# Scheduling of the label-chunk sums on the Scalar engine around the end of the unit loop, and the label-ring loads that follow them

A Trainium2 kernel in raw Bass, reviewed for correctness before it was run.

## The reference

~~~python
import numpy as np
import jax
import jax.numpy as jnp
def _softmax(x, axis=-1):
    return jax.nn.softmax(x, axis=axis)
def _gelu(x):
    return jax.nn.gelu(x, approximate=True)
def _silu(x):
    return jax.nn.silu(x)
def _sigmoid(x):
    return jax.nn.sigmoid(x)
def _layernorm(x, axis=-1, eps=1e-05):
    m = jnp.mean(x, axis=axis, keepdims=True)
    v = jnp.var(x, axis=axis, keepdims=True)
    return (x - m) / jnp.sqrt(v + eps)
def _scatter_add(tgt, idx, src, axis=0):
    return tgt.at[idx].add(src)
def _segment_sum(src, seg, n):
    return jax.ops.segment_sum(src, seg, n)
kernel_name = 'mk_rec_standalone_d1_rec_r8_a6d737'
def setup_inputs(seed: int=0):
    np.random.seed(seed)
    _w = jnp.asarray
    def _rec_inputs():
        import jax
        import jax.numpy as jnp
        _rk = jax.random.key(seed)
        r_x = -0.000112629 + 1.00026 * jax.random.normal(jax.random.fold_in(_rk, 1), (1024, 50, 300), jnp.float32)
        r_label_embedding = -1.64977e-06 + 0.999867 * jax.random.normal(jax.random.fold_in(_rk, 2), (1024, 200, 300), jnp.float32)
        return (r_x, r_label_embedding)
    r_x, r_label_embedding = _rec_inputs()
    def _L0_rec_setup():
        import jax, jax.numpy as jnp
        import numpy as np
        E, U, C, T, N, B, K = (300, 300, 4, 8, 50, 512, 200)
        P = E * (E - 1) // 2
        PAD = jnp.float32(-2 ** 32 + 1)
        def _attn_pool(x, mask, w_a, b_a, w_b):
            score = jnp.exp((x @ w_a + b_a) @ w_b)
            score = jnp.where(mask == 0, PAD, score)
            p = jax.nn.softmax(score, axis=1)
            return jnp.einsum('bne,bn->be', x, p[..., 0])
        key = jax.random.key(seed)
        ks = jax.random.split(key, 20)
        s = 0.02
        return {'x': jax.random.normal(ks[0], (B, N, E), jnp.float32), 'label_embedding': jax.random.normal(ks[1], (B, K, U), jnp.float32), 'w1': jax.random.normal(ks[2], (E, T), jnp.float32) * s, 'b1': jnp.zeros((T,), jnp.float32), 'w2': jax.random.normal(ks[3], (T, 1), jnp.float32) * s, 'w3': jax.random.normal(ks[4], (E, T), jnp.float32) * s, 'b3': jnp.zeros((T,), jnp.float32), 'w4': jax.random.normal(ks[5], (T, 1), jnp.float32) * s, 'w5': jax.random.normal(ks[6], (2 * E, E), jnp.float32) * s, 'b5': jnp.zeros((E,), jnp.float32), 'w6': jax.random.normal(ks[7], (E, E), jnp.float32) * s, 'b6': jnp.zeros((E,), jnp.float32), 'w7': jax.random.normal(ks[8], (P, E), jnp.float32) * s, 'b7': jnp.zeros((E,), jnp.float32), 'w8': jax.random.normal(ks[9], (2 * E, U), jnp.float32) * s, 'b8': jnp.zeros((U,), jnp.float32), 'v': jax.random.uniform(ks[10], (E, C), jnp.float32)}
    _L0_rec_all = _L0_rec_setup()
    _L0_rec_in = {k: v for k, v in _L0_rec_all.items() if k in ('w1', 'b1', 'w2', 'w3', 'b3', 'w4', 'w5', 'b5', 'w6', 'b6', 'w7', 'b7', 'w8', 'b8', 'v')}
    del _L0_rec_all
    return {'r_x': r_x, 'r_label_embedding': r_label_embedding, 'L0_rec_w1': _L0_rec_in['w1'], 'L0_rec_b1': _L0_rec_in['b1'], 'L0_rec_w2': _L0_rec_in['w2'], 'L0_rec_w3': _L0_rec_in['w3'], 'L0_rec_b3': _L0_rec_in['b3'], 'L0_rec_w4': _L0_rec_in['w4'], 'L0_rec_w5': _L0_rec_in['w5'], 'L0_rec_b5': _L0_rec_in['b5'], 'L0_rec_w6': _L0_rec_in['w6'], 'L0_rec_b6': _L0_rec_in['b6'], 'L0_rec_w7': _L0_rec_in['w7'], 'L0_rec_b7': _L0_rec_in['b7'], 'L0_rec_w8': _L0_rec_in['w8'], 'L0_rec_b8': _L0_rec_in['b8'], 'L0_rec_v': _L0_rec_in['v']}
def reference(r_x, r_label_embedding, L0_rec_w1, L0_rec_b1, L0_rec_w2, L0_rec_w3, L0_rec_b3, L0_rec_w4, L0_rec_w5, L0_rec_b5, L0_rec_w6, L0_rec_b6, L0_rec_w7, L0_rec_b7, L0_rec_w8, L0_rec_b8, L0_rec_v):
    import jax
    import jax.numpy as jnp
    def _L0_rec_ref(x, label_embedding, w1, b1, w2, w3, b3, w4, w5, b5, w6, b6, w7, b7, w8, b8, v):
        import jax, jax.numpy as jnp
        import numpy as np
        E, U, C, T, N, B, K = (300, 300, 4, 8, 50, 512, 200)
        P = E * (E - 1) // 2
        PAD = jnp.float32(-2 ** 32 + 1)
        def _attn_pool(x, mask, w_a, b_a, w_b):
            score = jnp.exp((x @ w_a + b_a) @ w_b)
            score = jnp.where(mask == 0, PAD, score)
            p = jax.nn.softmax(score, axis=1)
            return jnp.einsum('bne,bn->be', x, p[..., 0])
        mask = jnp.sign(jnp.sum(jnp.abs(x), axis=2))[..., None]
        q1 = _attn_pool(x, mask, w1, b1, w2)
        q2 = _attn_pool(x, mask, w3, b3, w4)
        h = jnp.concatenate([q1, q2], axis=1) @ w5 + b5
        f6 = h @ w6 + b6
        iu, ju = jnp.triu_indices(E, k=1)
        g = (v @ v.T)[iu, ju]
        cross = h[:, iu] * h[:, ju] * g
        f7 = cross @ w7 + b7
        out8 = jnp.concatenate([f6, f7], axis=1) @ w8 + b8
        return jnp.einsum('bu,bku->bk', out8, label_embedding)
    y = _L0_rec_ref(r_x, r_label_embedding, L0_rec_w1, L0_rec_b1, L0_rec_w2, L0_rec_w3, L0_rec_b3, L0_rec_w4, L0_rec_w5, L0_rec_b5, L0_rec_w6, L0_rec_b6, L0_rec_w7, L0_rec_b7, L0_rec_w8, L0_rec_b8, L0_rec_v)
    return y
_drawn_inputs = setup_inputs
def setup_inputs(seed=0):
    import zlib
    import numpy as np
    out = dict(_drawn_inputs(seed))
    spreads = {'L0_rec_b1': (0.0, 0.8),
     'L0_rec_b3': (0.0, 0.8),
     'L0_rec_b5': (0.0, 0.1),
     'L0_rec_b6': (0.0, 0.1),
     'L0_rec_b7': (0.0, 0.1),
     'L0_rec_b8': (0.0, 0.1)}
    factors = {'L0_rec_w1': 8.0, 'L0_rec_w2': 8.0, 'L0_rec_w3': 8.0, 'L0_rec_w4': 8.0}
    for name, (base, spread) in spreads.items():
        noise = np.random.default_rng([zlib.crc32(name.encode()), seed]).standard_normal(out[name].shape)
        drawn = base * np.exp(spread * noise) if base else spread * noise
        out[name] = jnp.asarray(drawn.astype(out[name].dtype))
    for name, factor in factors.items():
        out[name] = (out[name] * factor).astype(out[name].dtype)
    return out
~~~

## The kernel before

This version passed the check below.

Parts that the change does not touch are left out, as marked.

~~~python
from contextlib import ExitStack
import concourse.bass as bass
import numpy as np
from concourse import mybir
F32 = mybir.dt.float32
U32 = mybir.dt.uint32
BF16 = mybir.dt.bfloat16
ALU = mybir.AluOpType
ACT = mybir.ActivationFunctionType
AX = mybir.AxisListType
P = 128
E = 300
PAD = float(-2 ** 32 + 1)
REST = E - 2 * P
FOLD = 8
QUAD = 4
CUSTOM = (2, 2, 2, 2, 1)
NB = 8
LEFTS = ("A32", "A64", "B32", "B64", "B96", "C")
ORDER = (("A", 0), ("A", 1), ("D", 0), ("A", 2), ("own", 0), ("A", 3), ("D", 1), ("A", 4), ("own", 1), ("A", 5),
         ("D", 2), ("A", 6), ("own", 2), ("A", 7), ("own", 3), ("B", 0), ("B", 1), ("own", 4)) + tuple(
             ("B", k) for k in range(2, NB))
# ... lines 23 to 69 left out
                tiles.append(own[sum(CUSTOM[:k]) + j])
            elif kind == "D":
                tiles.append((base[left], 2 * P + 32 + (p + QUAD * k + j) % 12))
            else:
                tiles.append((base[left], "AB".index(kind) * P + (p + QUAD * k + j) % P))
    return np.array([t[0] for t in tiles]), np.array([t[1] for t in tiles])
LAST_ROWS = 50
UNITS, KINDS = unit_table()
BUFS = len(KINDS)
NU = len(UNITS)
SHORT = next(k for k, u in enumerate(UNITS) if KINDS[u[1]] == ("own", 4))
FIRST_USE = [min(k for k, u in enumerate(UNITS) if u[1] == b) for b in range(BUFS)]
LAST_USE = [max(k for k, u in enumerate(UNITS) if u[1] == b) for b in range(BUFS)]
NT = sum(u[3] for u in UNITS)
UNIT_TILE = [sum(u[3] for u in UNITS[:k]) for k in range(NU + 1)]
def rec_kernel(nc, x, label, w13, w24, w5, w6t, w8, bcols, b8, w7p, vleft, vright, out):
    B, N, _ = x.shape
    K = label.shape[1]
    HID = w24.shape[0]
    VC = vleft.shape[1] // NT
    CHUNKS = [(c * P, min(P, E - c * P)) for c in range((E + P - 1) // P)]
    NCH = len(CHUNKS)
    NBT = B // P
    NS = 2 * NBT
    UB = P // FOLD
    M = 2 * UB
    PARTS = P // 2 // UB
    T = N // FOLD
    TT = PARTS * T
    XSLOTS = 9
    LR = 5
    LC = K // LR
    LSLOTS = 17
    ROUNDS = [1 << k for k in range(FOLD.bit_length() - 1)]
    SSLOTS = 3
    CSLOTS = 4
    WSLOTS = 6
    AHEAD = 2
    WCOLS = QUAD * E
    SHIFT = FIRST_USE[KINDS.index(("A", 5))]
    BEGIN = [NU * (b // 2) + SHIFT * (b % 2) for b in range(NBT)]
    BEGIN[-1] += FIRST_USE[KINDS.index(("A", 6))] - SHIFT
    END = [p + NU for p in BEGIN]
    POS = END[-1]
    def live(p):
        return [b for b in range(NBT) if BEGIN[b] <= p < END[b]]
    def live_at(n):
        return live(NU * (n // BUFS) + FIRST_USE[n % BUFS])
    def folded(p):
        n = UNITS[p % NU][3]
        return 0 if len(live(p)) == 2 or n == 1 else min(1 if p >= END[-2] else 2, n - 1)
    BUFFERS = [n for n in range(BUFS * -(-POS // NU)) if
               NU * (n // BUFS) + LAST_USE[n % BUFS] < POS]
    DOTS = [(-34, -27), (-27, -20), (-20, 4), (4, 20), (22, 46), (46, 55), (55, 64), (64, 73), (73, 82), (82, 92),
            (105, 119), (128, 142), (151, 165), (174, 188), (197, 211), (220, 234)]
    START = DOTS[0][0]
    HEADED, POOLED = 2, 1
    ROWS = [[(t // T, t % T, hd) for t in range(TT) for hd in range(2) if s >= HEADED or t // T != POOLED]
            for s in range(NS)]
    PAIRS = [sum(len(rows) // 2 for rows in ROWS[:s]) for s in range(NS + 1)]
    WIDE = 10
    X_SLOT = [n % XSLOTS if n < WIDE * PARTS else XSLOTS - PARTS + n % PARTS for n in range(NS * PARTS)]
    X_BEFORE = [max([k for k in range(n) if X_SLOT[k] == X_SLOT[n]], default=None) for n in range(NS * PARTS)]
    X_COUNT = [X_SLOT[:n + 1].count(X_SLOT[n]) for n in range(NS * PARTS)]
    EXP, MAX, SOFT, WEIGH, POOL, DEN, POOL_OUT, TURN, TURN_OUT, MIX, H_OUT = range(11)
    LATE = (0, 1, 1, 2, 3, 8, 8, 9, 10, 12, 13)
    HEAD = {0: (0, 3, 4, 5, 5, 7, 7, 7, 8, 0, 0), 1: (0, 0, 0, 1, 1, 5, 5, 5, 5, 5, 8)}
    X_FREE = 7
    L_FREE = 7
    STORED = 7
    F7_OUT, F7_TURN, OUT8 = 1, 2, 4
    FOLD_MM, FOLD_OUT = DOTS[0][1], DOTS[1][1] - 2
    SUMS = {0: DOTS[0][1] - 1, 1: DOTS[1][1] - 2}
    G = DOTS[1][1]
    FIRST_W7 = G + 2
    WARM = DOTS[1][1] - 1 + HEAD[1][MIX]
    def at(event, q):
        return [s for s in range(NS) if DOTS[s][1] - 1 + HEAD.get(s, LATE)[event] == q]
    def whole(event, q):
        return [s // 2 for s in at(event, q) if s % 2 == 1]
    def ended(back, q):
        return [b for b in range(NBT) if END[b] - 1 + back == q]
    def by_step(n, s, q):
        a, z = DOTS[s]
        return n * min(max(q + 1 - a, 0), z - a) // (z - a)
    LATER = 11
    EARLY_ROWS = 130
    LABELS_BY = {START - 1: 0}
    for q in range(START, POS):
        done = 0
        for b in range(NBT - 1):
            steps = range(END[b] + LATER, END[b + 1] + LATER if b < NBT - 2 else POS)
            share = [1 if any(a <= k < z for a, z in DOTS) else 2 for k in steps]
            rows = K if b < NBT - 2 else EARLY_ROWS
            done += rows * sum(w for k, w in zip(steps, share) if k <= q) // sum(share)
        LABELS_BY[q] = done
    TAIL_CHUNKS = (NBT * K - LABELS_BY[POS - 1]) // LR
    STOP = POS + TAIL_CHUNKS
    for q in range(POS, STOP):
        LABELS_BY[q] = LABELS_BY[q - 1] + LR
    FIRST_SHARED = NBT * LC - TAIL_CHUNKS
    KIND = ["PDPDV"[(n - FIRST_SHARED) % 5] if n >= FIRST_SHARED else "D" for n in range(NBT * LC)]
    KIND[-2:] = "VD"
    IN_PSUM = NBT - 2
    L_END = [min(q for q in LABELS_BY if LABELS_BY[q] >= (n + 1) * LR) for n in range(NBT * LC)]
    FIRST_LATE = 13
    NARROW = 7
    X_WIDE_DONE, X_DONE = DOTS[WIDE - 1][1] + L_FREE, DOTS[NS - 1][1] + L_FREE
    H_DONE = DOTS[NS - 1][1] + LATE[H_OUT] + 11
    L_WIDE = next(n for n in range(2 * NARROW, NBT * LC, NARROW) if L_END[n - 1 - NARROW] >= X_DONE - 1)
    L_SLOT = [n % NARROW if n < L_WIDE else (n - L_WIDE + NARROW) % LSLOTS for n in range(NBT * LC)]
    L_BEFORE = [max([k for k in range(n) if L_SLOT[k] == L_SLOT[n]], default=None) for n in range(NBT * LC)]
    L_COUNT = [L_SLOT[:n + 1].count(L_SLOT[n]) for n in range(NBT * LC)]
    L_LOAD = []
    for n in range(NBT * LC):
        free = (L_END[L_BEFORE[n]] if L_BEFORE[n] is not None else
                X_WIDE_DONE if n < NARROW else H_DONE if L_SLOT[n] >= FIRST_LATE else X_DONE)
        L_LOAD.append(max([free] + L_LOAD[-1:] + [q + 2 for q in L_LOAD[-3:-2]]))
    assert all(a < z for a, z in zip(L_LOAD, L_END))
    def x_load_step(n):
        s, j = X_BEFORE[n] // PARTS, X_BEFORE[n] % PARTS
        first = DOTS[s][1] + X_FREE if s != 1 else 0
        return first + 4 * j if 0 <= first < SHIFT else first
    def labels_by(q):
        return LABELS_BY[min(q, STOP - 1)]
    def released(n):
        alone = KIND[n] == "D"
        return (l_used if alone else l_summed), sum((KIND[k] == "D") == alone for k in range(n + 1))
    def multiplied(n):
        return (l_product if KIND[n] == "V" else l_product_pool), KIND[:n + 1].count(KIND[n])
    ctx = ExitStack()
    with ctx:
        def sb(name, shape, dt=F32):
            return ctx.enter_context(nc.sbuf_tensor(name, shape, dt))
        def sem(name):
            return ctx.enter_context(nc.semaphore(name))
        def sems(name, n):
            return [sem(f"{name}{k}") for k in range(n)]
        stream = sb("stream", [P, max(XSLOTS * T, FIRST_LATE * LR) * E])
        xring = stream[:, 0:XSLOTS * T * E].rearrange("p (k t e) -> p k t e", k=XSLOTS, t=T)
        early = stream[:, 0:FIRST_LATE * LR * E].rearrange("p (k r e) -> p k r e", k=FIRST_LATE, r=LR)
        stage = sb("stage", [P, (LSLOTS - FIRST_LATE) * LR * E])
        late = stage[:].rearrange("p (k r e) -> p k r e", r=LR, e=E)
        lring = [early[:, k] for k in range(FIRST_LATE)] + [late[:, k] for k in range(LSLOTS - FIRST_LATE)]
        taken = [0]
        def staged(columns):
            taken[0] += columns
            assert taken[0] <= (LSLOTS - FIRST_LATE) * LR * E
            return stage[:, taken[0] - columns:taken[0]]
        wring = sb("wring", [P, WSLOTS, WCOLS])
        sring = sb("sring", [P, SSLOTS, 2, QUAD, P])
        cring = sb("cring", [P, CSLOTS, 2, QUAD, P])
        NAMES = ("A", "B") + LEFTS
        lefts = sb("lefts", [P, (len(NAMES) * 4 + 2) * P])
        hC = sb("hC", [P, 4, P])
        poolT = staged(5 * P).rearrange("p (q l) -> p q l", q=5)
        flat = staged(2 * E).rearrange("p (k e) -> p k e", k=2)
        flat7 = sb("flat7", [P, E])
        f7T = sb("f7T", [P, 2, P])
        wts = staged(TT * 2 * UB).rearrange("p (t h b) -> p t h b", t=TT, h=2)
        out8 = sb("out8", [P, 4, E])
        score = sb("score", [P, 2, K])
        w5sb = staged(5 * E).rearrange("p (q e) -> p q e", q=5)
        w68 = sb("w68", [P, 2, E])
        w8b = sb("w8b", [P, 2, E])
        wlast = sb("wlast", [P, E])
        ubc = sb("ubc", [P, 2, E + 1])
        onehot = sb("onehot", [P, UB])
        both = sb("both", [P, 2, UB])
        headmask = sb("headmask", [P, 2])
        den = sb("den", [P, 2, 2])
        denjunk = sb("denjunk", [P, 2])
        ident = sb("ident", [P, P])
        b8row = sb("b8row", [1, E])
        lastone = sb("lastone", [1, REST + 1])
        bcol = sb("bcol", [P, 3, NCH])
        gcol = sb("gcol", [P, NT])
        small = sb("small", [P, 3, 2, 3 * TT + 3 * PARTS])
        junk = sb("junk", [P, 2, 2, E], BF16)
        absjunk = sb("absjunk", [P, 2, E], BF16)
        absum = sb("absum", [P, 3, TT])
        masked = sb("masked", [P, 3, TT])
        padv = sb("padv", [P, 1])
        tick = sb("tick", [P, 1])
        cspace = cring[:].rearrange("p s h j l -> p (s h j l)")
        w1T = cspace[0:HID, 0:2 * E + 2].rearrange("p (k e) -> p k e", k=2)
        w2sb = sb("w2sb", [HID, 2])
        w2bc = sb("w2bc", [HID, 2, P])
        scratch = wring[:].rearrange("p s c -> p (s c)")
        vl, vr, vp = (scratch[:, k * NT * VC:(k + 1) * NT * VC] for k in range(3))
        last = (WSLOTS - 2) * WCOLS
        w8a, w6T = (scratch[:, last + k * NCH * E:last + k * NCH * E + NCH * (E + k)].rearrange(
            "p (c e) -> p c e", c=NCH) for k in range(2))
        headed = [[lefts[:, 0:T * E], lefts[:, T * E:2 * T * E]],
                  [cspace[:, 0:T * E], sring[:].rearrange("p s h j l -> p (s h j l)")[:, 0:T * E]]]
        headed = [[a.rearrange("p (t e) -> p t e", t=T) for a in of_half] for of_half in headed]
        A_ROWS, B_ROWS = P + 64, P + 96
        C_ROWS, D_ROWS = P + REST - 1, P + 11
        hrows = [nc.dram_tensor(f"hrows{b}", [A_ROWS + B_ROWS + C_ROWS + D_ROWS, P], F32, kind="Internal").ap()
                 for b in range(NBT)]
        A0, B0, C0 = 0, A_ROWS, A_ROWS + B_ROWS
        D0 = C0 + C_ROWS
        bank = [ctx.enter_context(nc.psum_tensor(f"bank{k}", [P, 512], F32)) for k in range(8)]
        acc, pooled, side = bank[0:4], bank[4:6], bank[6:8]
        ups = acc[2:4]
        folds = (acc[0], acc[1], pooled[1])
        setup_in = sem("setup_in")
        v_in = sem("v_in")
        w_in = sem("w_in")
        consts = sem("consts")
        vconsts = sem("vconsts")
        set_mm = sem("set_mm")
        u_ready = sem("u_ready")
        head_product = sem("head_product")
        head_sum = sem("head_sum")
        fold_mm = sem("fold_mm")
        fold_out = sem("fold_out")
        g_ready = sem("g_ready")
        x_in = sems("x_in", XSLOTS)
        l_in = sems("l_in", LSLOTS)
        s_in = sems("s_in", SSLOTS)
        lefta_in = sems("lefta_in", NBT)
        leftb_in = sems("leftb_in", NBT)
        w7_in = sems("w7_in", WSLOTS)
        dots_done = sem("dots_done")
# ... lines 295 to 306 left out
        a_ready = sem("a_ready")
        a_stored = sems("a_stored", NBT)
        bc_stored = sems("bc_stored", NBT)
        d_stored = sems("d_stored", NBT)
        c_ready = sem("c_ready")
        c_used = sem("c_used")
# ... lines 313 to 337 left out
        def _(sp):
# ... lines 339 to 342 left out
            def x_load(n):
                if X_BEFORE[n] is not None:
                    sp.wait_ge(x_used, X_BEFORE[n] // PARTS + 1)
                sp.dma_start(xring[:, X_SLOT[n]], x_v[n]).then_inc(x_in[X_SLOT[n]], 16)
            def l_load(n):
                if L_BEFORE[n] is not None:
                    sp.wait_ge(*released(L_BEFORE[n]))
                elif L_SLOT[n] >= FIRST_LATE:
                    sp.wait_ge(h_ready, NBT)
                else:
                    sp.wait_ge(x_used, WIDE if n < NARROW else NS)
                sp.dma_start(lring[L_SLOT[n]], label_v[n // LC, :, n % LC]).then_inc(l_in[L_SLOT[n]], 16)
            def turned(b, row, pitch, rows, tiles):
                return bass.AP(hrows[b].tensor, row * P, [[P, rows], [pitch * P, tiles], [1, P]])
# ... lines 357 to 369 left out
            def s_load(n):
                kind, own = KINDS[n % BUFS]
                s = s_in[n % SSLOTS]
                for b in live_at(n):
# ... lines 374 to 384 left out
                    for side in range(2):
# ... lines 386 to 399 left out
                        i0 = max(0, 2 * own - 1)
                        for k, (r0, r1) in enumerate(((0, REST), (REST, 2 * REST), (2 * REST, P))):
                            src = turned(b, C0, 0, r1 - r0, ni) if side else turned(b, C0 + 3 * i0 + 1 + k, 3, r1 - r0, ni)
                            sp.dma_start(tiles[r0:r1, j0:j0 + ni, :], src).then_inc(s, 16)
# ... lines 404 to 420 left out
            for q in range(START, STOP):
# ... lines 422 to 433 left out
                if q == 0:
                    for n in range(2, SSLOTS):
                        s_load(n)
                if 0 <= q < POS:
                    for n in BUFFERS:
                        if NU * (n // BUFS) + LAST_USE[n % BUFS] == q and n + SSLOTS in BUFFERS:
                            sp.wait_ge(c_ready, q + 1)
                            s_load(n + SSLOTS)
                    for b in whole(H_OUT, q - STORED):
                        if b >= 1:
                            left_load(b)
                for n in [n for n in range(NBT * LC) if L_LOAD[n] == q]:
                    l_load(n)
            for m in range(IN_PSUM, NBT):
                for alone in (True, False):
                    sp.wait_ge(*released(max(n for n in range((m + 1) * LC) if (KIND[n] == "D") == alone)))
                sp.dma_start(out_v[m], score[:, m % 2, :]).then_inc(last_stored[m % 2], 16)
            for m in range(IN_PSUM, NBT):
                sp.wait_ge(last_stored[m % 2], 16)
        @block.gpsimd
        def _(pool):
# ... lines 455 to 492 left out
            def scores_out(m):
                pool.wait_ge(*released((m + 1) * LC - 1))
                pool.dma_start(out_v[m], score[:, m % 2, :]).then_inc(out_stored[m % 2], 16)
            def products(n):
                m = n // LC
                pool.wait_ge(out8_ready, m + 1)
                pool.wait_ge(l_in[L_SLOT[n]], 16 * L_COUNT[n])
# ... lines 500 to 502 left out
            for q in range(START, STOP):
                for b in whole(H_OUT, q):
                    rows_out(b)
                for m in [m for m in range(IN_PSUM) if L_END[(m + 1) * LC - 1] + 1 == q]:
                    scores_out(m)
                for n in [n for n in range(FIRST_SHARED, NBT * LC) if KIND[n] == "P" and L_END[n] == q]:
                    products(n)
            for b in range(2):
                pool.wait_ge(out_stored[b], 16 * (IN_PSUM // 2))
        @block.tensor
        def _(pe):
# ... lines 514 to 519 left out
            def turn(src):
                dst = side_bank()
                for c, (o, n) in enumerate(CHUNKS):
                    mm = pe.transpose(dst[0:n, c * P:(c + 1) * P], src[:, o:o + n], ident[:])
                mm.then_inc(side_mm, 1)
# ... lines 525 to 540 left out
            def mix(b):
                pe.wait_ge(w_in, 16 * 12)
                pe.wait_ge(side_ev, ops[0])
                dst = side_bank()
                for c, (o, n) in enumerate(CHUNKS):
                    for q in range(5):
                        rows = P if q < 4 else 64 + REST
# ... lines 548 to 550 left out
            def fold_w8():
                pe.wait_ge(w_in, 16 * 12)
                pe.wait_ge(consts, 8)
                for (o, n), dst in zip(CHUNKS, folds):
                    if o + n == E:
                        n += 1
                        pe.matmul(dst[0:n, 0:E], lastone[:], b8row[:], start=True, stop=False)
                    for c, (_, nk) in enumerate(CHUNKS):
                        mm = pe.matmul(dst[0:n, 0:E], w6T[0:nk, c, o:o + n], w8a[0:nk, c, :],
                                       start=(c == 0 and n <= P and o + n <= E), stop=(c == NCH - 1))
                    mm.then_inc(fold_mm, 1)
            def keep_warm():
                for _ in range(15):
                    pe.matmul(acc[3][:, 0:E], ident[:], w5sb[:, 0, :], start=True, stop=True)
            def unit(p):
                _, _, j0, n = UNITS[p % NU]
                for b in live(p):
                    if p == BEGIN[b] and b >= 4:
                        pe.wait_ge(f7_out, b - 3)
                pe.wait_ge(c_ready, p + 1)
# ... lines 571 to 573 left out
                for j in range(n):
                    rows = P if p % NU != SHORT else LAST_ROWS
                    w = wring[0:rows, p % WSLOTS, j * E:(j + 1) * E]
                    for b in live(p):
                        mm = pe.matmul(acc[b % 4][:, 0:E], cring[0:rows, p % CSLOTS, b % 2, j0 + j, :], w,
                                       start=(p == BEGIN[b] and j == 0), stop=(p == END[b] - 1 and j == n - 1))
                mm.then_inc(c_used, 1)
            def out8_all(b):
# ... lines 582 to 597 left out
            for q in range(START, STOP):
                if 0 <= q < POS:
                    unit(q)
                for s in at(POOL, q):
# ... lines 602 to 617 left out
        def _(act):
# ... lines 619 to 654 left out
            def pools_out(s):
                act.wait_ge(den_done, 2 * (s + 1))
                nc.scalar.activation(flat[:, s % 2, :], pooled[s % 2][:, 0:E], ACT.Copy,
                                     scale=den[:, s % 2, 1:2]).then_inc(pool_out, 1)
            def pools_turned(s):
                src, b = side_bank(), s % 2 * (P // 2)
                by_head = [src[:, c * P:(c + 1) * P].rearrange("p (j h u) -> p h j u", h=2, u=UB) for c in range(NCH)]
                to = poolT[:, :, b:b + P // 2].rearrange("p q (j u) -> p q j u", u=UB)
                for c in range(2):
                    cp(to[:, c:4:2], by_head[c])
                act.wait_ge(consts, 2)
                for hd in range(2):
                    ins = cp(to[64 * hd:64 * hd + REST, 4], by_head[2][0:REST, hd])
                ins.then_inc(side_ev, 1)
            def features_out(b):
                src = side_bank()
                act.wait_ge(consts, 8)
                hA = left_of("A", b)
                biased(hA, src[:, 0:P], bcol[:, 0, 0:1]).then_inc(a_ready, 1)
                act.wait_ge(a_ready, b + 1)
                act.dma_start(hrows[b][A0:A0 + P], hA).then_inc(a_stored[b], 16)
                act.dma_start(hrows[b][A0 + P:A0 + A_ROWS], hA[0:A_ROWS - P]).then_inc(a_stored[b], 16)
                biased(left_of("B", b), src[:, P:2 * P], bcol[:, 0, 1:2])
                biased(hC[0:REST, b % 4, :], src[0:REST, 2 * P:3 * P], bcol[0:REST, 0, 2:3]).then_inc(side_ev, 1)
                act.wait_ge(side_ev, ops[0])
                act.sem_inc(h_ready, 1)
            def folded_out():
                act.wait_ge(consts, 8)
                for c, (_, n) in enumerate(CHUNKS):
                    act.wait_ge(fold_mm, c + 1)
                    dst = wlast[0:n + 1, :] if c == 2 else w68[:, c, :]
                    cp(dst, folds[c][0:n + 1 if c == 2 else n, 0:E]).then_inc(fold_out, 1)
            def f7_turned(b):
                src = side_bank()
                for c in range(2):
                    biased(f7T[:, c, :], src[:, c * P:(c + 1) * P], bcol[:, 2, c:c + 1])
                biased(hC[64:64 + REST, b % 4, :], src[0:REST, 2 * P:3 * P], bcol[0:REST, 2, 2:3]).then_inc(side_ev, 1)
            def out8_done(b):
                src = side_bank()
                if b >= IN_PSUM:
                    src = acc[b - IN_PSUM]
                if b >= 4:
                    act.wait_ge(*released((b - 3) * LC - 1))
                cp(out8[:, b % 4, :], src[:, 0:E]).then_inc(side_ev, 1)
                act.wait_ge(side_ev, ops[0])
                act.sem_inc(out8_ready, 1)
            def w7_load(p):
                u = p % NU
                a, z = UNIT_TILE[u] * E, UNIT_TILE[u + 1] * E
                if p >= WSLOTS:
                    act.wait_ge(c_used, p - WSLOTS + 1)
                act.dma_start(wring[:, p % WSLOTS, 0:z - a], w7p[:, a:z]).then_inc(w7_in[p % WSLOTS], 16)
            def w7_scale(p):
                u = p % NU
                first = UNIT_TILE[u]
                act.wait_ge(w7_in[p % WSLOTS], 16 * (p // WSLOTS + 1))
                for t in range(first, UNIT_TILE[u + 1] - folded(p)):
                    w = wring[:, p % WSLOTS, (t - first) * E:(t - first + 1) * E]
                    ins = nc.scalar.activation(w, w, ACT.Copy, scale=gcol[:, t:t + 1])
                ins.then_inc(w7_ready, 1)
            def sums(n):
                m, q0 = n // LC, n % LC * LR
                act.wait_ge(*multiplied(n))
                if m >= 2 and n == next(k for k in range(m * LC, n + 1) if KIND[k] != "D"):
                    act.wait_ge(out_stored[m % 2], 16 * (m // 2))
                for k in range(LR):
                    row = lring[L_SLOT[n]][:, k, :]
                    ins = nc.scalar.activation(row, row, ACT.Copy, accum_out=score[:, m % 2, q0 + k:q0 + k + 1])
                ins.then_inc(l_summed, 1)
            act.wait_ge(u_ready, 2)
            act.dma_start(vl, vleft).then_inc(v_in, 16)
            act.dma_start(vr, vright).then_inc(v_in, 16)
            for q in range(START, STOP):
                for s in range(NS):
                    for r in range(by_step(TT, s, q - 1), by_step(TT, s, q)):
                        absolute(s, r)
                for s in [s for s in SUMS if SUMS[s] == q]:
                    head_sums(s)
                for s in at(EXP, q):
                    exps(s)
                if q == FOLD_OUT:
                    folded_out()
                for s in at(SOFT, q):
                    softexp(s)
                if 0 <= q < POS:
                    if q + WSLOTS - 1 < POS:
                        w7_load(q + WSLOTS - 1)
                    if q + AHEAD < POS:
                        w7_scale(q + AHEAD)
                for s in at(POOL_OUT, q):
                    pools_out(s)
                if q == -1:
                    for p in range(AHEAD):
                        w7_scale(p)
                for b in ended(F7_OUT, q):
                    act.wait_ge(c_used, END[b])
                    cp(flat7[:], acc[b % 4][:, 0:E]).then_inc(f7_out, 1)
                for s in at(TURN_OUT, q):
                    pools_turned(s)
                for b in whole(H_OUT, q):
                    features_out(b)
                for b in ended(F7_TURN, q - 1):
                    f7_turned(b)
                for b in ended(OUT8, q - 1):
                    out8_done(b)
                for n in [n for n in range(FIRST_SHARED, NBT * LC) if KIND[n] != "D" and L_END[n] == q]:
                    sums(n)
        @block.vector
        def _(dve):
            nc.vector.memset(padv[:], PAD).then_inc(vconsts, 1)
            dve.wait_ge(setup_in, 32)
            nc.vector.tensor_copy(w2bc[:], w2sb[:].unsqueeze(2).to_broadcast([HID, 2, P])).then_inc(vconsts, 1)
            for hd in range(2):
                dve.wait_ge(set_mm, hd + 1)
                nc.vector.tensor_copy(ubc[:, hd, :], ups[hd][:, 0:E + 1]).then_inc(u_ready, 1)
            dve.wait_ge(u_ready, 2)
            def masks():
                dve.wait_ge(consts, 4)
                nc.vector.tensor_reduce(onehot[:], ident[:].rearrange("p (u f) -> p u f", f=FOLD), AX.X,
                                        ALU.add).then_inc(vconsts, 1)
                nc.vector.tensor_reduce(headmask[:], ident[:].rearrange("p (j h u) -> p h j u", h=2, u=UB), AX.XY,
                                        ALU.add).then_inc(vconsts, 1)
                dve.wait_ge(vconsts, 4)
                nc.vector.tensor_copy(both[:], onehot[:].unsqueeze(1).to_broadcast([P, 2, UB])).then_inc(vconsts, 1)
            def g_sums():
                dve.wait_ge(g_ready, 1)
                nc.vector.tensor_reduce(gcol[:], vp.rearrange("p (t c) -> p t c", c=VC), AX.X,
                                        ALU.add).then_inc(g_ready, 1)
                dve.wait_ge(g_ready, 2)
            def score_row(s, r):
                c, t, hd = ROWS[s][r]
                n, k = s * PARTS + c, PAIRS[s] + r // 2
                if t == 0 and hd == 0:
                    dve.wait_ge(x_in[X_SLOT[n]], 16 * X_COUNT[n])
                if r % 2 == 0 and k >= 2:
                    dve.wait_ge(dots_done, k - 1)
                ins = nc.vector.scalar_tensor_tensor(
                    out=junk[:, k % 2, r % 2, :], in0=xring[:, X_SLOT[n], t, :], scalar=1.0,
                    in1=(ups[hd] if s < HEADED else ubc[:, hd])[:, 0:E], op0=ALU.mult, op1=ALU.mult, accum_out=dots[s % 3][:, hd, c * T + t:c * T + t + 1])
                if r % 2 == 1:
                    ins.then_inc(dots_done, 1)
            LINKS = 3 + 2 * len(ROUNDS)
            def linked(ins, n, j):
                ins.then_inc(link, 1)
                dve.wait_ge(link, n * LINKS + j)
            def carry():
                nc.vector.memset(tick[:], 0.0)
            def maxima(n):
                k = n % 3
                dve.wait_ge(exp_done, n + 1)
                dve.wait_ge(abs_done, (n + 1) * TT)
                linked(nc.vector.tensor_scalar(masked[:, k, :], absum[:, k, :], 0.0, None, ALU.is_equal), n, 1)
                carry()
                for hd in range(2):
                    ins = nc.vector.copy_predicated(expo[k][:, hd, :], masked[:, k, :].bitcast(U32),
                                                    padv[:].to_broadcast([P, TT]))
                linked(ins, n, 2)
                linked(nc.vector.tensor_reduce(maxi[k], by_part(expo[k]), AX.X, ALU.max), n, 3)
                carry()
                for i, d in enumerate(ROUNDS):
                    linked(nc.vector.stream_shuffle(maxo[k], maxi[k], [q ^ d for q in range(32)]), n, 4 + 2 * i)
                    linked(nc.vector.tensor_tensor(maxi[k], maxi[k], maxo[k], ALU.max), n, 5 + 2 * i)
                nc.vector.tensor_tensor(by_part(expo[k]), by_part(expo[k]),
                                        maxi[k].unsqueeze(3).to_broadcast([P, 2, PARTS, T]),
                                        ALU.subtract).then_inc(max_done, 1)
            def weights(n):
                k = n % 3
                dve.wait_ge(prob_raw, n + 1)
                if n >= 1:
                    dve.wait_ge(x_used, n)
                nc.vector.tensor_tensor(
                    wts, prob[k].rearrange("p h t -> p t h").unsqueeze(3).to_broadcast([P, TT, 2, UB]),
                    onehot[:].unsqueeze(1).unsqueeze(1).to_broadcast([P, TT, 2, UB]), ALU.mult).then_inc(wts_done, 1)
                nc.vector.tensor_reduce(part[k], by_part(prob[k]), AX.X, ALU.add).then_inc(wts_done, 1)
            def denominators(n):
                dve.wait_ge(x_used, n + 1)
                nc.vector.scalar_tensor_tensor(
                    out=denjunk[:], in0=pooled[n % 2][:, E:E + 2], scalar=1.0, in1=headmask[:], op0=ALU.mult,
                    op1=ALU.mult, accum_out=den[:, n % 2, 0:1]).then_inc(den_done, 1)
                dve.wait_ge(den_done, 2 * n + 1)
                nc.vector.reciprocal(den[:, n % 2, 1:2], den[:, n % 2, 0:1]).then_inc(den_done, 1)
            def loads_of(n):
                kind, k = KINDS[n % BUFS]
                return len(live_at(n)) * ((10, 6, 6, 6, 10)[k] if kind == "own" else 1)
            def landed(n):
                return sum(loads_of(k) for k in range(n % SSLOTS, n + 1, SSLOTS))
            def products(p):
                left, buf, j0, n = UNITS[p % NU]
                nb = p // NU * BUFS + buf
                tiles = live(p)
                rows = P if p % NU != SHORT else LAST_ROWS
                for b in tiles:
                    if p == BEGIN[b]:
                        dve.wait_ge(h_ready, b + 1)
                    if p == BEGIN[b] + 2:
                        dve.wait_ge(lefta_in[b], 16 * 2)
                    if p == BEGIN[b] + 4 - b % 2:
                        dve.wait_ge(leftb_in[b], 16 * 4)
                dve.wait_ge(s_in[nb % SSLOTS], 16 * landed(nb))
                if p >= CSLOTS:
                    dve.wait_ge(c_used, p - CSLOTS + 1)
                if len(tiles) == 1:
                    b, whole = tiles[0], n - folded(p)
                    cut = lambda ring, k, j, m: ring[0:rows, k, b % 2, j:j + m, :]
                    one = left_of(left, b)[0:rows] if left != "own" else None
                    for j in range(j0 + whole, j0 + n):
                        t = UNIT_TILE[p % NU] + j - j0
                        nc.vector.scalar_tensor_tensor(
                            out=cut(cring, p % CSLOTS, j, 1)[:, 0],
                            in0=one if one is not None else cut(sring, nb % SSLOTS, j + 2, 1)[:, 0],
                            scalar=gcol[0:rows, t:t + 1], in1=cut(sring, nb % SSLOTS, j, 1)[:, 0],
                            op0=ALU.mult, op1=ALU.mult)
                    in0 = (one.unsqueeze(1).to_broadcast([rows, whole, P]) if one is not None
                           else cut(sring, nb % SSLOTS, 2, whole))
                    nc.vector.tensor_tensor(cut(cring, p % CSLOTS, j0, whole), in0, cut(sring, nb % SSLOTS, j0, whole),
# ... lines 870 to 880 left out
            def label_row(m, k):
                n, r = m * LC + k // LR, k % LR
                user = acc[m - IN_PSUM][:, 0:E] if m >= IN_PSUM else out8[:, m % 4, :]
                if k == 0:
                    dve.wait_ge(out8_ready, m + 1)
                    if m >= 2:
                        dve.wait_ge(out_stored[m % 2], 16 * (m // 2))
                if KIND[n] == "P":
                    return
                if r == 0:
                    dve.wait_ge(l_in[L_SLOT[n]], 16 * L_COUNT[n])
                if KIND[n] == "V":
                    if r == 0:
                        rows = lring[L_SLOT[n]]
# ... lines 895 to 903 left out
            for q in range(START, STOP):
                if 0 <= q < POS:
                    products(q)
                for s in range(NS):
# ... lines 908 to 921 left out
def kernel(**inputs):
# ... lines 923 to 943 left out
    arrays = {
        "x": padded_x,
        "label": given["r_label_embedding"],
        "w13": np.concatenate([par("w1").T, par("b1")[:, None], par("w3").T, par("b3")[:, None]], 1),
        "w24": np.concatenate([par("w2"), par("w4")], 1),
        "w5": par("w5"),
        "w6t": np.concatenate([par("w6").T, par("b6")[:, None]], 1),
        "w8": par("w8"),
        "bcols": np.concatenate([cols(par("b5")), cols(par("b6")), cols(par("b7"))], 1),
# ... lines 953 to 959 left out
    args = [nc.dram_tensor(name, a.shape, mybir.dt.from_np(a.dtype), kind="ExternalInput").ap()
            for name, a in arrays.items()]
    users, labels = given["r_label_embedding"].shape[:2]
    args.append(nc.dram_tensor("scores", (users, labels), F32, kind="ExternalOutput").ap())
# ... lines 964 to 967 left out
~~~

## The change

In the tail, label chunks are shared: some are dotted on the Vector engine alone, others are multiplied on GpSimd or Vector and summed on the Scalar engine. GpSimd can multiply its first chunks well before the unit loop ends, since their labels and their users' `out8` are already there. The change moves the Scalar engine's sums of the first three GpSimd chunks to steps POS-6, POS-4 and POS-2. That takes work off the start of the tail, and `L_LOAD` is told that those ring slots come free earlier.

~~~diff
--- before.py
+++ after.py
@@ -171,8 +171,10 @@
     KIND = ["PDPDV"[(n - FIRST_SHARED) % 5] if n >= FIRST_SHARED else "D" for n in range(NBT * LC)]
     KIND[-2:] = "VD"
     IN_PSUM = NBT - 2
     L_END = [min(q for q in LABELS_BY if LABELS_BY[q] >= (n + 1) * LR) for n in range(NBT * LC)]
+    FIRST_POOL = [n for n in range(FIRST_SHARED, NBT * LC) if KIND[n] == "P"][:3]
+    SUM_STEP = {n: POS - 6 + 2 * k for k, n in enumerate(FIRST_POOL)}
     FIRST_LATE = 13
     NARROW = 7
     X_WIDE_DONE, X_DONE = DOTS[WIDE - 1][1] + L_FREE, DOTS[NS - 1][1] + L_FREE
     H_DONE = DOTS[NS - 1][1] + LATE[H_OUT] + 11
@@ -181,9 +183,9 @@
     L_BEFORE = [max([k for k in range(n) if L_SLOT[k] == L_SLOT[n]], default=None) for n in range(NBT * LC)]
     L_COUNT = [L_SLOT[:n + 1].count(L_SLOT[n]) for n in range(NBT * LC)]
     L_LOAD = []
     for n in range(NBT * LC):
-        free = (L_END[L_BEFORE[n]] if L_BEFORE[n] is not None else
+        free = (SUM_STEP.get(L_BEFORE[n], L_END[L_BEFORE[n]]) if L_BEFORE[n] is not None else
                 X_WIDE_DONE if n < NARROW else H_DONE if L_SLOT[n] >= FIRST_LATE else X_DONE)
         L_LOAD.append(max([free] + L_LOAD[-1:] + [q + 2 for q in L_LOAD[-3:-2]]))
     assert all(a < z for a, z in zip(L_LOAD, L_END))
     def x_load_step(n):
@@ -756,9 +758,9 @@
                 for b in ended(F7_TURN, q - 1):
                     f7_turned(b)
                 for b in ended(OUT8, q - 1):
                     out8_done(b)
-                for n in [n for n in range(FIRST_SHARED, NBT * LC) if KIND[n] != "D" and L_END[n] == q]:
+                for n in [n for n in range(FIRST_SHARED, NBT * LC) if KIND[n] != "D" and SUM_STEP.get(n, L_END[n]) == q]:
                     sums(n)
         @block.vector
         def _(dve):
             nc.vector.memset(padv[:], PAD).then_inc(vconsts, 1)
~~~

## The check

The check is the build for the chip, then a run in the instruction-level simulator with its race detector on. The run must end, and the outputs must be finite and agree with the reference within bounds. The ways it can end:

A. it passes
B. a data race: two accesses to the same memory (SBUF, PSUM or DRAM) that nothing orders, a PSUM bank conflict among them
C. a semaphore race: a wait that different increments can meet, or an increment or clear that is not ordered with a wait and can change what the wait sees
D. deadlock or hang: instructions wait on each other for ever, whether the build finds the cycle, the simulator stops, or the run times out
E. NaN or inf turns up in an output or on the way
F. wrong values: finite, but they differ from the reference by more than the check allows
G. a read of memory that was never written or still holds another tile's data, or an access out of bounds
H. the build refuses the kernel: no space, an operand or instruction that the hardware rules do not allow, or a check of the builder such as low-precision accumulation
I. the chip stops the program with an error

## The review, before the run

**Numbers.** B = 1024 gives NBT = 8, and LC = 40, so there are 320 chunks. `LABELS_BY[POS-1]` is 6·200 + 130 = 1330, so `TAIL_CHUNKS` = 270 // 5 = 54 and `FIRST_SHARED` = 266. The pattern "PDPDV" gives 266 P, 267 D, 268 P, 269 D, 270 V, 271 P, 272 D, 273 P. `L_END[266+k]` is POS+k. `FIRST_POOL` is [266, 268, 271], so `SUM_STEP` is {266: POS-6, 268: POS-4, 271: POS-2}. Chunk 270 keeps step POS+4.

**Deadlock from summing before `L_END`.** The sum of 266 waits on `l_product_pool`. GpSimd runs ahead of the steps. Before `products(266)` its stream holds only `rows_out` and `scores_out(0..5)`, all due earlier.
- `out8_ready` reaches 7 in ACT step END[6]+4, well before POS-6 if FIRST_USE of ("A", 6) is some dozens of units, as the order of buffers suggests.
- Loads 266, 268 and 271 follow `l_used` of chunks 249, 251 and 254, which DVE finishes before POS.
- At POS-6 ACT has already issued `w7_scale(POS-4)`. PE can therefore run through unit POS-4, and DVE, with `CSLOTS` = 4, through its last product. No cycle found.

**Build assertion.** `L_LOAD[283]` becomes POS-1, held there by `L_LOAD[282]`. `L_LOAD[285]` is POS+1 and `L_LOAD[288]` is POS+4. All are below their `L_END`, so the assert holds.

**Score columns.** The first non-D chunk of m = 6 is still 266, so the `out_stored` wait still precedes every ACT write of that row block. ACT and DVE columns are disjoint. Safe.

**Product counts.** `multiplied(271)` is (`l_product_pool`, 3) and GpSimd issues 266, 268, 271 in that order. `multiplied(270)` is (`l_product`, 1) from DVE. Both safe.

**Release counts: the least trusted place.** `released(n)` turns a chunk into a count: `sum((KIND[k] == "D") == alone for k in range(n + 1))`. That is right only if ACT sums shared chunks in increasing n. Before the change it did. Now ACT's order is 266, 268, 271, 270, 273, because 271 moved to POS-2 and 270 (V) stayed at POS+4.

`released(270)` is still (`l_summed`, 3). The third increment now comes from the sum of 271. The wait for 270's slot is therefore met before 270 has been summed, or perhaps even multiplied.

**Who reuses that slot.** In the wide region `L_SLOT` cycles with period 17, so `L_BEFORE[287]` = 270. SP reaches `l_load(287)` in step POS+4. It has just passed `l_load(286)`, which waits for `l_used` ≥ 268, meaning DVE is done with 269. It then does `sp.wait_ge(*released(L_BEFORE[n]))` with `l_summed` ≥ 3, already true, and starts the DMA into `lring[L_SLOT[270]]`.

At that moment DVE is only starting its in-place "V" product on those rows. ACT's `sums(270)` comes later still, behind `out8_done(7)`, the F7 steps and `act.wait_ge(*multiplied(n))`. Nothing SP has waited on covers either access:
- `l_summed` = 3 carries ACT's history up to 271, and GpSimd's products.
- `l_used` = 268 carries DVE's history up to 269.

The DMA write is unordered with DVE's read and write and with ACT's read and write of the same SBUF bytes.

The load also bumps the same `l_in` semaphore without being ordered after DVE's wait for 270's load. The Trainium skill's "DMA: Bandwidth & Descriptors" page warns against two loads on one semaphore when both are in flight. The conflicting write comes before that increment, so the memory race should be reported first. If nothing reported it, 270's scores would be wrong.

`released(271)` = 4 now means 270's sum is done too. That is late but safe. From 273 on, the counts agree with the order again. The final SP waits use the counts at the ends of blocks 6 and 7, where the counts agree with the order, and are sound.

**Numerics and shapes.** Unchanged.

Chances: A 4%, B 83%, C 6%, D 3%, E 0%, F 3%, G 1%, H 0%, I 0%.
Forecast: B

## The result

The version failed with a data race.

~~~text
RaceCondition: Single-core race (core 0)
WRITE(stream) without proper synchronization with prior op WRITE(stream) which is DVE instruction #3060, but this WRITE is only synchronized with DVE instructions through #3059. The current op is SDMA packets on HWDGE queue of SP (qSPDynamicHW) engines 0,1,2,3,4,5,6,7,8,9,10,11,12,13,14,15 (#874 on engine 0).
Prior Instruction I-15872 : DVE TensorTensor wait:S[l_in8]>=144 out=[dt.float32@stream_set+12000:[[19500, 128], [1, 1500]]] in=[dt.float32@stream_set+12000:[[19500, 128], [1, 1500]], dt.float32@bank0_set:[[512, 128], [0, 5], [1, 300]]] op=AluOpType.mult  update:S[l_product]++1
Current Instruction I-1740 :  SP DMACopy wait:S[l_summed]>=3 out=[dt.float32@stream_set+12000:[[19500, 128], [1, 1500]]] in=[dt.float32@in_label_set+53770500:[[60000, 128], [1, 1500]]] queue=qSPDynamicHW mode=Copy oob_is_err=True cce_op=AluOpType.bypass single_packet=False ant_dge_precooked=True  update:S[l_in8]+=16
~~~

## The repair

A later version passed the same check. Against the failing version:

~~~diff
--- before.py
+++ after.py
@@ -166,20 +166,20 @@
     TAIL_CHUNKS = (NBT * K - LABELS_BY[POS - 1]) // LR
     STOP = POS + TAIL_CHUNKS
     for q in range(POS, STOP):
         LABELS_BY[q] = LABELS_BY[q - 1] + LR
     FIRST_SHARED = NBT * LC - TAIL_CHUNKS
     KIND = ["PDPDV"[(n - FIRST_SHARED) % 5] if n >= FIRST_SHARED else "D" for n in range(NBT * LC)]
     KIND[-2:] = "VD"
     IN_PSUM = NBT - 2
     L_END = [min(q for q in LABELS_BY if LABELS_BY[q] >= (n + 1) * LR) for n in range(NBT * LC)]
-    FIRST_POOL = [n for n in range(FIRST_SHARED, NBT * LC) if KIND[n] == "P"][:3]
-    SUM_STEP = {n: POS - 6 + 2 * k for k, n in enumerate(FIRST_POOL)}
+    FIRST_POOL = [n for n in range(FIRST_SHARED, NBT * LC) if KIND[n] == "P"][:2]
+    SUM_STEP = {n: POS - 4 + 2 * k for k, n in enumerate(FIRST_POOL)}
     FIRST_LATE = 13
     NARROW = 7
     X_WIDE_DONE, X_DONE = DOTS[WIDE - 1][1] + L_FREE, DOTS[NS - 1][1] + L_FREE
     H_DONE = DOTS[NS - 1][1] + LATE[H_OUT] + 11
     L_WIDE = next(n for n in range(2 * NARROW, NBT * LC, NARROW) if L_END[n - 1 - NARROW] >= X_DONE - 1)
     L_SLOT = [n % NARROW if n < L_WIDE else (n - L_WIDE + NARROW) % LSLOTS for n in range(NBT * LC)]
     L_BEFORE = [max([k for k in range(n) if L_SLOT[k] == L_SLOT[n]], default=None) for n in range(NBT * LC)]
     L_COUNT = [L_SLOT[:n + 1].count(L_SLOT[n]) for n in range(NBT * LC)]
     L_LOAD = []
~~~

## Why

**The fault.** `released(n)` converts a chunk number into a count on a semaphore shared by many chunks: `sum((KIND[k] == "D") == alone for k in range(n + 1))`. "`l_summed` has reached this count" means "chunk n has been summed" for every shared chunk n only if ACT sums the shared chunks in increasing n.

The new lines break that order. `FIRST_POOL` picks only chunks of kind "P", so its first three are 266, 268 and 271. `SUM_STEP` sends them to POS-6, POS-4 and POS-2. Chunk 270 is of kind "V" and lies between 268 and 271. It is not in the table, so `SUM_STEP.get(n, L_END[n])` leaves it at `L_END[270]`, which is POS+4. ACT now sums 266, 268, 271, 270, while `released(270)` is still (`l_summed`, 3). The third increment comes from 271.

**How the message comes about.**
- The DMA waits on `S[l_summed]>=3`. Its source offset is 53770500 = 7·7680000 + 7·1500, which is chunk 7 of the last user block, so n = 287.
- Its target is `stream_set+12000` = 8·1500, ring slot 8. It raises `l_in8`.
- The DVE instruction multiplies five rows of slot 8 in place by `bank0`. That is `acc[m - IN_PSUM]` for m = 6, so this is a V chunk of block 6. The ring period of 17 and the count of 3 make it chunk 270.

SP issues the load of 287 after `l_load(286)`, which waits for the release of D chunk 269 on `l_used`. That fits "only synchronized with DVE instructions through #3059", one short of the product of 270. Neither wait covers that product. The checker reported the two writes. ACT's later sum of 270, which reads and rewrites the same rows, is equally uncovered by those waits.

**The repair.** `[:2]` in place of `[:3]` removes the fault. Only 266 and 268 move, and no V chunk lies between them. ACT's order is again 266, 268, 270, 271, 273. The third increment of `l_summed` is the sum of 270, which itself follows DVE's product through `multiplied(n)`.

This cures the race: the wait again means what SP needs. `released` itself is unchanged and still relies on the order, so moving another shared chunk's sum past a V chunk's sum would break that order again.

The change from `POS - 6` to `POS - 4` is not needed for the race. With two entries, either start gives 266 before 268 and both before 270. No run shows the two edits apart, so this rests on the code.

**Not settled.** The message does not name the instruction behind #3059; that it belongs to chunk 269 is inferred from SP's order. What scores the failing version would have given is not shown.

## On a chip

It could do harm on a chip: the load of chunk 287 may land in slot 8 before or while DVE multiplies chunk 270, or before ACT sums it, and the scores of chunk 270, of chunk 287 (whose rows DVE's in-place product may then overwrite) or of both could be wrong without an error. This rests on the code and on the Trainium skill's "Trainium Architecture — The Big Picture", which calls unsynchronised access to the same memory a real hazard; whether the DMA would win in practice was not run.

## The review in hindsight

The review was right, and the deciding step was to write out ACT's new order, "266, 268, 271, 270, 273", next to the count in `released`. From that it took (`l_summed`, 3) for chunk 270, found 287 as the chunk that reuses its slot, and named DVE's in-place product as the access left uncovered. The tool message confirms each of these: the wait value, the chunk in the DMA's source offset, the slot, and the V product reading `bank0`.

It also asked what SP's earlier wait on `l_used` already covered, and found that it stops at chunk 269. That closed a path by which DVE's product might have been ordered by accident. Its reason for choosing B over a semaphore race, that the conflicting write comes before the increment of the shared `l_in`, agrees with the report.

## What to carry to other kernels

When a wait derives its value by counting items up to n on a shared semaphore, it assumes that the increments come in the order of n. Any change that moves some items to another step needs the producer's full new order written out beside that count, including items of a kind that the change does not mention. Then find the next user of each buffer whose count is now met early, and check whether the other waits it has passed cover every late access to that buffer.
